# A change to a kernel

A Trainium2 kernel in raw Bass. Each change is traced through the code before it is run; then its result is given, and at the end why.

## The inputs

The reference program's inputs, by name, type and shape:

~~~text
x: float32 [128, 64, 128]
ctx_1024: float32 [128, 64, 128]
mask_1xS2_if1: int32 [1, 64]
L0_xattn_ln1_g: float32 [128]
L0_xattn_ln1_b: float32 [128]
L0_xattn_w_qkv: float32 [384, 128]
L0_xattn_w_prj1: float32 [128, 128]
L0_xattn_b_prj1: float32 [128]
L0_xattn_ln2_g: float32 [128]
L0_xattn_ln2_b: float32 [128]
L0_xattn_w_q: float32 [128, 128]
L0_xattn_w_kv: float32 [256, 128]
L0_xattn_w_prj2: float32 [128, 128]
L0_xattn_b_prj2: float32 [128]
L0_xattn_ln3_g: float32 [128]
L0_xattn_ln3_b: float32 [128]
L0_xattn_w_fc1: float32 [512, 128]
L0_xattn_b_fc1: float32 [512]
L0_xattn_w_fc2: float32 [128, 512]
L0_xattn_b_fc2: float32 [128]
L1_xattn_norm_w: float32 [128]
L1_xattn_Wq: float32 [128, 128]
L1_xattn_Wkv: float32 [256, 128]
L1_xattn_Wo: float32 [128, 128]
L2_xattn_Wqkv: float32 [128, 384]
L2_xattn_Wo1: float32 [128, 128]
L2_xattn_bo1: float32 [128]
L2_xattn_g1: float32 [128]
L2_xattn_b1: float32 [128]
L2_xattn_Wq: float32 [128, 128]
L2_xattn_Wk: float32 [128, 128]
L2_xattn_Wv: float32 [128, 128]
L2_xattn_Wo2: float32 [128, 128]
L2_xattn_bo2: float32 [128]
L2_xattn_g2: float32 [128]
L2_xattn_b2: float32 [128]
L2_xattn_W1: float32 [128, 512]
L2_xattn_bf1: float32 [512]
L2_xattn_W2: float32 [512, 128]
L2_xattn_bf2: float32 [128]
L2_xattn_g3: float32 [128]
L2_xattn_b3: float32 [128]
L3_xattn_Wqkv: float32 [128, 384]
L3_xattn_bqkv: float32 [384]
L3_xattn_Wos: float32 [128, 128]
L3_xattn_bos: float32 [128]
L3_xattn_Wq: float32 [128, 128]
L3_xattn_bq: float32 [128]
L3_xattn_Wkv: float32 [128, 256]
L3_xattn_bkv: float32 [256]
L3_xattn_Woc: float32 [128, 128]
L3_xattn_boc: float32 [128]
L3_xattn_W1: float32 [128, 512]
L3_xattn_b1: float32 [512]
L3_xattn_W2: float32 [512, 128]
L3_xattn_b2: float32 [128]
~~~

## The kernel

This version passes the check below. Parts that the changes do not touch are left out, as marked.

~~~python
from contextlib import ExitStack
import numpy as np
import concourse.bass as bass
from concourse import mybir
F32 = mybir.dt.float32
BF16 = mybir.dt.bfloat16
I32 = mybir.dt.int32
ALU = mybir.AluOpType
ACT = mybir.ActivationFunctionType
AX_X = mybir.AxisListType.X
P = 128
SEQS, LEN, DIM = 128, 64, 128
HEADS, HD = 16, 8
HID = 512
PAIRS = SEQS * LEN // P
STREAMS = 16
ROUNDS = PAIRS // STREAMS
LAYERS = 7
PER_ROUND = LAYERS * STREAMS
UNITS = PER_ROUND * ROUNDS
QUADS, SLOTS = 4, 4
HALVES = 2
HCH = HID // P
RING = 4
LAG = 1
QKV, TURN_IN, STATS = 2, 3, 4
VALUES, TURN_OUT, OUT = 2, 3, 4
MLP_TURN, UP, DOWN = 5, 6, 7
FIRST = 24
SCALE = float(HD) ** -0.5
MASKED = -1e30
MLP_H_STEP = 5
L0_SELF, L0_CROSS, L1_CROSS, L2_SELF, L2_CROSS, L3_SELF, L3_CROSS = range(LAYERS)
CROSS = {L0_CROSS, L1_CROSS, L2_CROSS, L3_CROSS}
PRE_NORM = {L0_SELF: 1e-5, L0_CROSS: 1e-5, L1_CROSS: 1e-6, L3_SELF: 1e-6, L3_CROSS: 1e-6}
POST_NORM = {L2_SELF: (0, 1e-5), L2_CROSS: (1, 1e-5)}
MLP = {L0_CROSS: 0, L2_CROSS: 1, L3_CROSS: 2}
MLP_PRE_NORM = {L0_CROSS: 1e-5, L3_CROSS: 1e-6}
MLP_POST_NORM = {L2_CROSS: (2, 1e-6)}
GELU = {L0_CROSS: ACT.Gelu, L2_CROSS: ACT.Gelu, L3_CROSS: ACT.Gelu_apprx_tanh}
MASK = {L0_SELF: 0, L2_SELF: 1, L2_CROSS: 2}
QK_BIAS = {L0_SELF: 12, L0_CROSS: 14, L3_SELF: 16, L3_CROSS: 18}
N_BIAS = 20
KV_ROW, KV_HOME = 2 * SLOTS * P, SLOTS - 1
Q_COLS, K_COLS, V_COLS = slice(0, P), slice(P, 2 * P), slice(2 * P, 3 * P)
CTX_TURN, H_TURN, ATTN_TURN, MLP_TURNED = range(4)
def stream_of(j):
    return j % STREAMS
def behind(j):
    return LAG * STREAMS * (j % 2)
def layer_of(j):
    return (j - behind(j)) % PER_ROUND // STREAMS
def round_of(j):
    return (j - behind(j)) // PER_ROUND
def in_program(n):
    return behind(n) <= n < UNITS + behind(n)
def exists(r, j):
    return not isinstance(r, int) or in_program(PER_ROUND * r + j)
def has_mlp(r, j):
    return exists(r, j) and layer_of(j) in MLP
def turns_of(n):
    return [part for part, there in ((H_TURN, in_program(n + TURN_IN)), (ATTN_TURN, in_program(n - TURN_OUT)),
                                     (MLP_TURNED, in_program(n - MLP_TURN) and layer_of(n - MLP_TURN) in MLP))
            if there]
class Norm:
    def __init__(self, sb, name, eps, steps, root):
        self.stats = sb(f"{name}_stats", [P, RING, 6])
        self.mean_var = sb(f"{name}_mean_var", [P, RING, 2])
        self.mean_sq = sb(f"{name}_mean_sq", [P, RING])
        self.var_eps = sb(f"{name}_var_eps", [P, RING])
        self.rstd = sb(f"{name}_rstd", [P, RING])
        self.normed = sb(f"{name}_normed", [P, RING, DIM])
        self.eps, self.steps, self.root = eps, steps, root
class Signal:
    def __init__(self, sem, per_layer=1, ring=1):
        self.sem = sem
        self.per_layer = [per_layer.get(layer, 0) if isinstance(per_layer, dict) else per_layer
                          for layer in range(LAYERS)]
        self.ring = ring
        self.round = STREAMS // ring * sum(self.per_layer)
        self.table = {}
    def total(self, n):
        if n not in self.table:
            self.table[n] = sum(self.per_layer[layer_of(i)] for i in range(n % self.ring, n + 1, self.ring)
                                if in_program(i))
        return self.table[n]
    def at(self, r, j, m=None):
        short = 0 if m is None else m - self.per_layer[layer_of(j)]
        if isinstance(r, int):
            return self.total(PER_ROUND * r + j) + short
        return r * self.round + (self.total(j) + short)
class PhaseSignal:
    def __init__(self, sem, happens):
        self.sem, self.happens = sem, happens
        self.table = {}
    def total(self, n):
        if n not in self.table:
            self.table[n] = sum(self.happens(i) for i in range(-STATS, n + 1))
        return self.table[n]
    def at(self, r, j):
        if isinstance(r, int):
            return self.total(PER_ROUND * r + j)
        return r * PER_ROUND + self.total(j)
def build(nc, a, out):
    ctx = ExitStack()
    with ctx:
        def sb(name, shape, dt=F32):
            return ctx.enter_context(nc.sbuf_tensor(name, shape, dt))
        def sem(name):
            return ctx.enter_context(nc.semaphore(name))
        def signal(name, per_layer=1, ring=1):
            return Signal(sem(name), per_layer, ring)
        ident = sb("ident", [P, P])
        half_ident = sb("half_ident", [P, 2, LEN], BF16)
        half_mask = sb("half_mask", [P, 2, 3, LEN], BF16)
# ... lines 116 to 151 left out
        x = sb("x", [P, STREAMS, DIM])
        x_bias = sb("x_bias", [P, STREAMS, DIM])
        ctx_t = sb("ctx_t", [P, STREAMS, P])
        qkv_rows = sb("qkv_rows", [P, RING, 3, P])
        k_slots = sb("k_slots", [P, RING, SLOTS, P])
        v_ones = sb("v_ones", [P, RING, 2, 32, HEADS // 2])
        zeros = sb("zeros", [P, KV_ROW])
        kv_dram = nc.dram_tensor("kv_dram", (RING, (P + 1) * KV_ROW), F32).ap()
        row_max = sb("row_max", [P, HEADS])
        shifted = sb("shifted", [P, 2, HALVES, 512])
        probs = sb("probs", [P, HALVES, 4, P])
        pv_sb = sb("pv_sb", [P, HALVES, P])
        recip = sb("recip", [P, HEADS])
        attn = sb("attn", [P, 2, DIM])
# ... lines 166 to 169 left out
        rope_a = sb("rope_a", [P, 2, P])
        rope_b = sb("rope_b", [P, 2, P])
        def banks(name, n=1):
            return ctx.enter_context(nc.psum_tensor(name, [P, n, 512] if n > 1 else [P, 512], F32))
# ... lines 174 to 176 left out
        ps_wide = banks("ps_wide")
        ps_turn = banks("ps_turn")
# ... lines 179 to 182 left out
        setup_mem = sem("setup_mem")
# ... lines 184 to 186 left out
        def turns_there(n):
            return 1 if turns_of(n) else 0
# ... lines 189 to 199 left out
        turns_ready = PhaseSignal(sem("turns_ready"), turns_there)
# ... lines 201 to 204 left out
        recip_done = signal("recip_done")
        attn_ready = signal("attn_ready")
        residual_done = signal("residual_done")
        mlp_residual_done = signal("mlp_residual_done", with_mlp)
# ... lines 209 to 211 left out
        pre_steps = signal("pre_steps", {n: 2 if n == L1_CROSS else 1 for n in PRE_NORM})
        rope_steps = signal("rope_steps", {L1_CROSS: 4})
        rope_ready = signal("rope_ready", {L1_CROSS: 1})
        twice = {n: 32 if n == L1_CROSS else 16 for n in range(LAYERS)}
        kv_written = [signal(f"kv_written{c}", twice, RING) for c in range(RING)]
        k_landed = [signal(f"k_landed{c}", 16, RING) for c in range(RING)]
        v_landed = [signal(f"v_landed{c}", 32, RING) for c in range(RING)]
        zeroed = sem("zeroed")
        rows_cleared = sem("rows_cleared")
        probs_ready = signal("probs_ready", HALVES)
        pv_copied = signal("pv_copied")
        turned_copied = PhaseSignal(sem("turned_copied"), turns_there)
        gelu_ready = signal("gelu_ready", with_mlp)
        rows_ready = signal("rows_ready", {n: 1 for n in range(LAYERS) if n != L1_CROSS})
        rope_v_ready = signal("rope_v_ready", {L1_CROSS: 1})
        post_rstd = signal("post_rstd", {n: 5 for n in POST_NORM})
        mlp_rstd = signal("mlp_rstd", {n: 3 for n in MLP_PRE_NORM})
# ... lines 229 to 239 left out
        x_bias_ready = signal("x_bias_ready")
        mlp_x_bias_ready = signal("mlp_x_bias_ready", with_mlp)
        def k_windows(c):
            lead = KV_HOME * P
            rows = kv_dram[c, lead:lead + P * KV_ROW].rearrange("(m x) -> m x", x=SLOTS * KV_ROW)
            return rows[:, 0:SLOTS * (KV_ROW - P)].rearrange("m (s y) -> m s y", s=SLOTS)[:, :, 0:SLOTS * P]
        def kv_rows(c):
            return kv_dram[c, 0:P * KV_ROW].rearrange("(p n x) -> p n x", n=2 * SLOTS, x=P)
        x_dram = a["x"].rearrange("(r n two) t c -> r n (two t) c", two=2, n=STREAMS)
        ctx_dram = a["ctx_1024"].rearrange("(r n two) t c -> r n (two t) c", two=2, n=STREAMS)
        out_dram = out.rearrange("(r n two) t c -> r n (two t) c", two=2, n=STREAMS)
        def of_round(dram, r, s):
            if isinstance(r, int):
                return dram[r, s]
            return dram[bass.ds(r, 1), s, :, :].rearrange("r p c -> (r p) c")
        BODY = range(FIRST, FIRST + PER_ROUND)
        LAST = range(FIRST, PER_ROUND + LAG * STREAMS + DOWN + 2)
        def rounds(eng, phase):
            for j in range(-STATS, FIRST):
                phase(0, j)
            with eng.Fori(0, ROUNDS - 1) as r:
                for j in BODY:
                    phase(r, j)
            for j in LAST:
                phase(ROUNDS - 1, j)
        def pre_source(j):
            return (x_in if layer_of(j) == L0_SELF else x)[:, stream_of(j), :]
        def turned_parts(r, j):
            if isinstance(r, int):
                return turns_of(PER_ROUND * r + j)
            return [H_TURN, ATTN_TURN] + ([MLP_TURNED] if layer_of(j - MLP_TURN) in MLP else [])
        def load_count(r, j):
            return r * 16 + 16 * (round_of(j) + 1)
        def first_round(r, j):
            return isinstance(r, int) and PER_ROUND * r + j < STREAMS + behind(j)
        def attention_x(layer):
            return post_x_ready if layer in POST_NORM else residual_done
        def last_x(layer):
            if layer in MLP:
                return mlp_post_x_ready if layer in MLP_POST_NORM else mlp_residual_done
            return attention_x(layer)
        def col(name, lo=0):
            return a[name][lo:lo + P].unsqueeze(1)
        def row(name):
            return a[name].unsqueeze(0).to_broadcast([P, DIM])
        def chunks(name, n):
            return a[name].rearrange("(n p) c -> p n c", p=P) if n > 1 else a[name]
# ... lines 287 to 299 left out
        N_FIRST = len(loads)
# ... lines 301 to 329 left out
        N_LOADS = len(loads)
        def load_constants(eng, which):
            for n in range(which, N_LOADS, 3):
                done = (first_in_pool if n < N_FIRST else consts_in_pool) if which == 2 else \
                       (first_in if n < N_FIRST else consts_in)
                eng.dma_start(*loads[n]).then_inc(done, 16)
        pool_first, pool_all = len(range(2, N_FIRST, 3)), len(range(2, N_LOADS, 3))
        def wait_first_loads(eng):
            eng.wait_ge(first_in, 16 * (N_FIRST - pool_first))
            eng.wait_ge(first_in_pool, 16 * pool_first)
        def wait_other_loads(eng):
            eng.wait_ge(consts_in, 16 * (N_LOADS - N_FIRST - (pool_all - pool_first)))
            eng.wait_ge(consts_in_pool, 16 * (pool_all - pool_first))
        def by_row(cols):
            return cols.rearrange("p (g d n) -> p g n d", n=SLOTS, d=HD)
        def by_head(cols):
            return cols.rearrange("p (g n d) -> p g n d", n=SLOTS, d=HD)
        def by_parity(cols):
            return cols.rearrange("p (e d h) -> p h e d", e=2, d=HD)
        def by_pair(cols):
            return cols.rearrange("p (h e d) -> p h e d", e=2, d=HD)
        scaled_to = [(by_row(w_q[:, 0, :]), 0), (by_row(w_k[:, 0, :]), 0), (by_parity(w_v[:, 0, :]), 0),
# ... lines 352 to 356 left out
        def setup_psum(n):
            bank = ps_scores[:, n // 4, :] if n < 4 * QUADS else ps_scores_t[:, :]
            return bank[:, (n % 4) * P:(n % 4 + 1) * P]
        N_MEM = 13
        STORED_0 = 1
        with nc.Block() as block:
            @block.sync
            def _(sp):
                load_constants(sp, 0)
                def spread(r, j):
                    c = j % RING
                    rows = kv_rows(c)
                    if layer_of(j) == L1_CROSS:
                        sp.wait_ge(rope_ready.sem, rope_ready.at(r, j))
                        sp.dma_start(rows[:, KV_HOME, :], qkv_rows[:, c, 1, :]).then_inc(kv_written[c].sem, 16)
                        sp.wait_ge(rope_v_ready.sem, rope_v_ready.at(r, j))
                        sp.dma_start(rows[:, KV_HOME + SLOTS, :], qkv_rows[:, c, 2, :]).then_inc(kv_written[c].sem, 16)
                    else:
                        sp.wait_ge(rows_ready.sem, rows_ready.at(r, j))
                        sp.dma_start(rows[:, KV_HOME::SLOTS, :], qkv_rows[:, c, 1:3, :]).then_inc(kv_written[c].sem, 16)
                    sp.wait_ge(kv_written[c].sem, kv_written[c].at(r, j))
                    sp.dma_start(k_slots[:, c, :, :], k_windows(c)).then_inc(k_landed[c].sem, 16)
                    v_home = rows[:, KV_HOME + SLOTS, :].rearrange("(b k) x -> k b x", b=2)
                    for e in range(2):
                        sp.dma_start(v_ones[64 * e:64 * e + 64, c, :, HD * e:HD * e + HD, :],
                                     v_home[:, :, 64 * e:64 * e + 64]).then_inc(v_landed[c].sem, 16)
                def load_next(r, j, n):
                    s = stream_of(j)
                    sp.wait_ge(x_bias_ready.sem, x_bias_ready.at(r, j))
                    sp.dma_start(x_in[:, s, :], of_round(x_dram, n, s)).then_inc(x_loaded[s], 16)
                    sp.wait_ge(turns_ready.sem, turns_ready.at(r, j - TURN_IN))
                    sp.dma_start(ctx_in[:, s, :], of_round(ctx_dram, n, s)).then_inc(ctx_loaded[s], 16)
                def store(r, j, n):
                    s = stream_of(j)
                    sp.wait_ge(mlp_residual_done.sem, mlp_residual_done.at(r, j))
                    sp.dma_start(of_round(out_dram, n, s), x[:, s, :]).then_inc(stored[s], 16)
                sp.wait_ge(zeroed, 1)
                for c in range(RING):
                    sp.dma_start(kv_rows(c).rearrange("p n x -> p (n x)"), zeros[:, :]).then_inc(rows_cleared, 16)
                for s in [*range(0, STREAMS, 2), *range(1, STREAMS, 2)]:
                    sp.dma_start(x_in[:, s, :], x_dram[0, s]).then_inc(x_loaded[s], 16)
                    sp.dma_start(ctx_in[:, s, :], ctx_dram[0, s]).then_inc(ctx_loaded[s], 16)
                sp.wait_ge(rows_cleared, 16 * RING)
                def phase(r, j, this, following):
                    if exists(r, j + QKV):
                        spread(r, j + QKV)
                    i = j - FIRST
                    if following is not None and i >= 0 and layer_of(i) == L0_SELF and in_program(i):
                        load_next(r, i, following)
                    i = j - DOWN - 1
                    if exists(r, i) and layer_of(i) == L3_CROSS:
                        store(r, i, this)
                for j in range(-STATS, FIRST):
                    phase(0, j, 0, None)
                with sp.Fori(0, ROUNDS - 1) as r:
                    this, following = sp.snap(r + 0), sp.snap(r + 1)
                    for j in BODY:
                        phase(r, j, this, following)
                for j in LAST:
                    phase(ROUNDS - 1, j, ROUNDS - 1, None)
                for s in range(STREAMS):
                    sp.wait_ge(stored[s], 16 * ROUNDS + STORED_0)
            @block.gpsimd
            def _(pool):
                load_constants(pool, 2)
                pool.memset(zeros[:, :], 0.0).then_inc(zeroed, 1)
                pool.memset(b_o_rows[:, L1_CROSS, :], 0.0).then_inc(setup_mem, 1)
                pool.memset(biases[:, N_BIAS - len(QK_BIAS) * 2:], 0.0).then_inc(setup_mem, 1)
                pool.memset(bias_wide[:, :], 0.0).then_inc(setup_mem, 1)
# ... lines 426 to 431 left out
                def inverse_root(r, j, norm):
                    b = j % RING
                    var = norm.mean_sq[:, b:b + 1] if layer_of(j) == L1_CROSS else norm.mean_var[:, b, 1:2]
                    pool.wait_ge(norm.steps.sem, norm.steps.at(r, j))
                    pool.tensor_tensor(norm.var_eps[:, b:b + 1], var, eps[norm.eps[layer_of(j)]][:, :],
                                       ALU.add).then_inc(norm.root.sem, 1)
                    pool.wait_ge(norm.root.sem, norm.root.at(r, j, 1))
                    pool.tensor_tensor(norm.rstd[:, b:b + 1], norm.var_eps[:, b:b + 1], minus_half[:, :],
                                       ALU.pow).then_inc(norm.root.sem, 1)
                def normalised(r, j, norm, src, rms=False):
                    b = j % RING
                    if not rms:
                        pool.tensor_tensor(norm.normed[:, b, :], src, norm.mean_var[:, b, 0:1]
                                           .to_broadcast([P, DIM]), ALU.subtract).then_inc(norm.root.sem, 1)
                        src = norm.normed[:, b, :]
                    pool.wait_ge(norm.root.sem, norm.root.at(r, j, 2 if rms else 3))
                    return pool.tensor_tensor(norm.normed[:, b, :], src, norm.rstd[:, b:b + 1]
                                              .to_broadcast([P, DIM]), ALU.mult)
                def pre_norm_end(r, j):
                    layer = layer_of(j)
                    if layer in PRE_NORM:
                        inverse_root(r, j, pre_norm)
                        normalised(r, j, pre_norm, pre_source(j), rms=layer == L1_CROSS) \
                            .then_inc(h_ready.sem, 1)
                def mlp_norm_end(r, j):
                    if layer_of(j) in MLP_PRE_NORM:
                        inverse_root(r, j, mlp_norm)
                        normalised(r, j, mlp_norm, x[:, stream_of(j), :]) \
                            .then_inc(mlp_h_ready.sem, MLP_H_STEP)
                def post_norm_end(r, j, norm, g, ready):
                    s, b = stream_of(j), j % RING
                    inverse_root(r, j, norm)
                    normalised(r, j, norm, x[:, s, :]).then_inc(norm.root.sem, 1)
                    pool.wait_ge(norm.root.sem, norm.root.at(r, j, 4))
                    pool.tensor_tensor(norm.normed[:, b, :], norm.normed[:, b, :], post_g[:, g, :],
                                       ALU.mult).then_inc(norm.root.sem, 1)
                    pool.wait_ge(norm.root.sem, norm.root.at(r, j, 5))
                    pool.tensor_tensor(x[:, s, :], norm.normed[:, b, :], post_b[:, g, :],
                                       ALU.add).then_inc(ready.sem, 1)
                def attention_bias(r, j):
                    layer, s = layer_of(j), stream_of(j)
                    if layer == L0_SELF:
                        pool.wait_ge(x_loaded[s], load_count(r, j))
                        src = x_in
                        if not first_round(r, j):
# ... lines 477 to 483 left out
                def mlp_bias(r, j):
                    layer, s = layer_of(j), stream_of(j)
                    pool.wait_ge(attention_x(layer).sem, attention_x(layer).at(r, j))
                    pool.tensor_tensor(x_bias[:, s, :], x[:, s, :], b_2_rows[:, MLP[layer], :],
                                       ALU.add).then_inc(mlp_x_bias_ready.sem, 1)
                def phase(r, j):
                    out, down = j - OUT, j - DOWN
                    if exists(r, j + 1):
                        attention_bias(r, j + 1)
                    if exists(r, down) and layer_of(down) in MLP_POST_NORM:
                        post_norm_end(r, down, mlp_post_norm, MLP_POST_NORM[layer_of(down)][0], mlp_post_x_ready)
                    if exists(r, out) and layer_of(out) in POST_NORM:
                        post_norm_end(r, out, post_norm, POST_NORM[layer_of(out)][0], post_x_ready)
                    if has_mlp(r, out):
                        mlp_norm_end(r, out)
                        mlp_bias(r, out)
                    if exists(r, j + STATS):
                        pre_norm_end(r, j + STATS)
                rounds(pool, phase)
            @block.scalar
            def _(act):
                load_constants(act, 1)
                wait_other_loads(act)
                act.wait_ge(setup_mem, N_MEM)
                act.wait_ge(setup_dve, SETUP_DVE)
                def copy_turned(r, j):
                    act.wait_ge(turns_ready.sem, turns_ready.at(r, j))
                    if exists(r, j + TURN_IN) and layer_of(j + TURN_IN) == L0_SELF:
                        nc.scalar.copy(ctx_t[:, stream_of(j + TURN_IN), :], ps_turn[:, 0:P]).then_inc(ctx_turned, 1)
                    parts = turned_parts(r, j)
                    lo, hi = parts[0], parts[-1] + 1
                    nc.scalar.copy(turned[:, lo:hi, :], ps_turn[:, lo * P:hi * P]
                                   .rearrange("p (n t) -> p n t", t=P)).then_inc(turned_copied.sem, 1)
                def copy_rows(r, j):
                    act.wait_ge(qkv_ready.sem, qkv_ready.at(r, j))
                    nc.scalar.copy(qkv_rows[:, j % RING, :, :], ps_wide[:, 0:3 * P]
                                   .rearrange("p (n t) -> p n t", t=P)).then_inc(rows_ready.sem, 1)
                def copy_rope_v(r, j):
                    act.wait_ge(qkv_ready.sem, qkv_ready.at(r, j))
                    nc.scalar.copy(qkv_rows[:, j % RING, 2, :], ps_turn[:, 0:P]).then_inc(rope_v_ready.sem, 1)
                def copy_pv(r, j):
                    act.wait_ge(pv_ready.sem, pv_ready.at(r, j))
                    nc.scalar.copy(pv_sb[:, :, :], ps_out[:, 0:256].rearrange("p (u t) -> p u t", u=2)) \
                        .then_inc(pv_copied.sem, 1)
                def gelus(r, j):
                    act.wait_ge(hidden_ready.sem, hidden_ready.at(r, j))
                    nc.scalar.activation(gelu[:, :, :], ps_wide[:, :].rearrange("p (c t) -> p c t", c=HCH),
                                         GELU[layer_of(j)]).then_inc(gelu_ready.sem, 1)
                def exps(r, j, u):
                    act.wait_ge(scores_t_ready.sem, scores_t_ready.at(r, j, u + 1))
                    nc.scalar.activation(probs[:, u, :, :], ps_scores_t[:, :]
                                         .rearrange("p (h t) -> p h t", h=4), ACT.Exp,
                                         scale=SCALE).then_inc(probs_ready.sem, 1)
                def phase(r, j):
                    if exists(r, j - VALUES):
                        copy_pv(r, j - VALUES)
                    if exists(r, j - 1):
                        exps(r, j - 1, 0)
                    if exists(r, j + QKV):
                        if layer_of(j + QKV) == L1_CROSS:
                            copy_rope_v(r, j + QKV)
                        else:
                            copy_rows(r, j + QKV)
                    if exists(r, j - 1):
                        exps(r, j - 1, 1)
                    if has_mlp(r, j - UP):
                        gelus(r, j - UP)
                    if turned_parts(r, j):
                        copy_turned(r, j)
                rounds(act, phase)
            @block.tensor
            def _(pe):
# ... lines 556 to 563 left out
                ins.then_inc(setup_pe, 1)
                pe.wait_ge(setup_dve, SETUP_WIDE)
                for i, layer in enumerate((0, 5, 6)):
                    nc.tensor.matmul(ps_turn[:, i * P:(i + 1) * P], b_v_wide[:, i, :], w_o[:, layer, :],
                                     start=True, stop=True)
                ins = nc.tensor.matmul(ps_turn[:, 384:388], order[:, :], natural_b[:, :], start=True, stop=True)
                ins.then_inc(setup_pe, 1)
                pe.wait_ge(setup_dve, SETUP_BIAS)
                nc.tensor.transpose(ps_out[:, 0:P], bias_wide[:, :], ident[:, :]).then_inc(setup_pe, 1)
                pe.wait_ge(setup_dve, SETUP_DVE)
                pe.wait_ge(setup_mem, N_MEM)
                def scores(r, j):
                    layer, c = layer_of(j), j % RING
                    if layer == L1_CROSS:
                        pe.wait_ge(rope_ready.sem, rope_ready.at(r, j))
                    pe.wait_ge(k_landed[c].sem, k_landed[c].at(r, j))
                    pe.wait_ge(shifted_ready.sem, shifted_ready.at(r, j - 1))
                    for g in range(QUADS):
                        rows = slice(32 * g, 32 * g + 32)
                        for b in range(2):
                            ins = nc.tensor.matmul(ps_scores[64 * b:64 * b + 64, g, 0:256],
                                                   qkv_rows[rows, c, 0, 64 * b:64 * b + 64],
                                                   k_slots[rows, c, :, 64 * b:64 * b + 64],
                                                   start=True, stop=layer not in MASK)
                    if layer in MASK:
                        for half in range(2):
                            for g in range(QUADS):
                                rows = slice(32 * g, 32 * g + 32)
                                for b in range(2):
                                    ins = nc.tensor.matmul(ps_scores[64 * b:64 * b + 64, g, 0:256],
                                                           half_ident[rows, half, :],
                                                           half_mask[rows, half, MASK[layer], :].unsqueeze(1)
                                                           .to_broadcast([32, SLOTS, LEN]),
                                                           start=False, stop=half == 1)
                    ins.then_inc(scores_ready.sem, 1)
                def values(r, j):
                    c = j % RING
                    pe.wait_ge(v_landed[c].sem, v_landed[c].at(r, j))
                    pe.wait_ge(attn_ready.sem, attn_ready.at(r, j - 1))
                    pe.wait_ge(probs_ready.sem, probs_ready.at(r, j))
                    for u in range(HALVES):
                        for b in range(2):
                            for h in range(4):
                                ins = nc.tensor.matmul(ps_out[32 * h:32 * h + 32,
                                                              u * P + 64 * b:u * P + 64 * b + 64],
                                                       v_ones[:, c, b, :, 4 * u + h],
                                                       probs[:, u, h, 64 * b:64 * b + 64], start=True, stop=True)
                    ins.then_inc(pv_ready.sem, 1)
                def transposes(r, j, u):
                    pe.wait_ge(shifted_ready.sem, shifted_ready.at(r, j, u + 1))
                    if u:
                        pe.wait_ge(probs_ready.sem, probs_ready.at(r, j, 1))
                    for h in range(4):
                        ins = nc.tensor.transpose(ps_scores_t[:, h * P:(h + 1) * P],
                                                  shifted[:, j % 2, u, h * P:(h + 1) * P], ident[:, :])
                    ins.then_inc(scores_t_ready.sem, 1)
                def turned_free(r, j):
                    pe.wait_ge(turned_copied.sem, turned_copied.at(r, j - 1))
                def wide_read(r, j):
                    if exists(r, j):
                        if layer_of(j) == L1_CROSS:
                            pe.wait_ge(rope_steps.sem, rope_steps.at(r, j))
                        else:
                            pe.wait_ge(rows_ready.sem, rows_ready.at(r, j))
                def qkv(r, j):
                    layer = layer_of(j)
# ... lines 630 to 649 left out
                def residuals_read(r, j):
                    pe.wait_ge(residual_done.sem, residual_done.at(r, j - OUT))
                    pe.wait_ge(mlp_residual_done.sem, mlp_residual_done.at(r, j - DOWN))
                def mlp_down(r, j):
                    pe.wait_ge(gelu_ready.sem, gelu_ready.at(r, j))
                    for c in range(HCH):
                        ins = nc.tensor.matmul(ps_turn[:, 256:384], gelu[:, c, :], w_2[:, MLP[layer_of(j)], c, :],
                                               start=c == 0, stop=c == HCH - 1)
                    ins.then_inc(mlp_y_ready.sem, 1)
                def project(r, j):
                    nc.tensor.matmul(ps_turn[:, P:2 * P], turned[:, ATTN_TURN, :], w_o[:, layer_of(j), :],
                                     start=True, stop=True).then_inc(y_ready.sem, 1)
                def pv_t(r, j):
                    pe.wait_ge(pv_copied.sem, pv_copied.at(r, j))
                    for u in range(HALVES):
                        ins = nc.tensor.transpose(ps_out[:, 256 + u * P:256 + (u + 1) * P], pv_sb[:, u, :],
                                                  ident[:, :])
                    ins.then_inc(pv_t_ready.sem, 1)
# ... lines 668 to 677 left out
                def turns(r, j):
# ... lines 679 to 681 left out
                    if has_mlp(r, j - MLP_TURN):
                        unit = j - MLP_TURN
                        layer = layer_of(unit)
                        if layer in MLP_PRE_NORM:
                            pe.wait_ge(mlp_h_ready.sem, mlp_h_ready.at(r, unit))
                            src = mlp_norm.normed[:, unit % RING, :]
                        else:
                            pe.wait_ge(attention_x(layer).sem, attention_x(layer).at(r, unit))
                            src = x[:, stream_of(unit), :]
                        ins = nc.tensor.transpose(ps_turn[:, 384:512], src, ident[:, :])
                    if exists(r, j + TURN_IN):
                        unit = j + TURN_IN
                        layer, s = layer_of(unit), stream_of(unit)
                        if layer in PRE_NORM:
                            pe.wait_ge(h_ready.sem, h_ready.at(r, unit))
                            src = pre_norm.normed[:, unit % RING, :]
                        else:
                            if layer_of(unit - STREAMS) in POST_NORM:
                                pe.wait_ge(post_x_ready.sem, post_x_ready.at(r, unit - STREAMS))
                            src = x[:, s, :]
                        if layer == L0_SELF:
                            pe.wait_ge(ctx_loaded[s], load_count(r, unit))
                            nc.tensor.transpose(ps_turn[:, 0:P], ctx_in[:, s, :], ident[:, :])
                        ins = nc.tensor.transpose(ps_turn[:, P:2 * P], src, ident[:, :])
                    if exists(r, j - TURN_OUT):
                        ins = nc.tensor.transpose(ps_turn[:, 256:384], attn[:, (j - TURN_OUT) % 2, :], ident[:, :])
                    ins.then_inc(turns_ready.sem, 1)
                def phase(r, j):
                    if exists(r, j):
                        scores(r, j)
                    if exists(r, j - VALUES):
                        values(r, j - VALUES)
                    if exists(r, j - 1):
                        transposes(r, j - 1, 0)
                    turned_free(r, j)
                    if not turned_parts(r, j - 1):
                        residuals_read(r, j - 1)
                    if has_mlp(r, j - DOWN):
                        mlp_down(r, j - DOWN)
                    if exists(r, j - OUT):
                        project(r, j - OUT)
                    if exists(r, j + QKV):
                        qkv(r, j + QKV)
                    if exists(r, j - VALUES):
                        pv_t(r, j - VALUES)
                    if exists(r, j - 1):
                        transposes(r, j - 1, 1)
                    if has_mlp(r, j - UP):
                        mlp_up(r, j - UP)
                    if turned_parts(r, j):
                        turns(r, j)
                rounds(pe, phase)
            @block.vector
            def _(dve):
                v = nc.vector
                for rows, one, zero in ((slice(0, 64), 16, 24), (slice(64, 128), 24, 16)):
                    v.memset(v_ones[rows, :, :, one:one + HD, :], 1.0).then_inc(setup_mem, 1)
                    v.memset(v_ones[rows, :, :, zero:zero + HD, :], 0.0).then_inc(setup_mem, 1)
                    v.memset(v_ones[rows, :, :, 24 - one:32 - one, :], 0.0).then_inc(setup_mem, 1)
                wait_first_loads(dve)
                for s in range(STREAMS):
                    v.memset(x[:, s, 0:1], 0.0).then_inc(stored[s], STORED_0)
                done = [0]
                def step(ins):
                    done[0] += 1
                    ins.then_inc(setup_dve, 1)
                def settle():
                    dve.wait_ge(setup_dve, done[0])
                dve.wait_ge(setup_pe, 1)
                def like(dst, src):
                    if len(dst.shape) == 2:
                        return src
                    return by_pair(src) if dst.shape[2] == 2 else by_head(src)
# ... lines 755 to 842 left out
                def mlp_norm_begin(r, j):
                    if layer_of(j) in MLP_PRE_NORM:
                        dve.wait_ge(residual_done.sem, residual_done.at(r, j))
                        dve.wait_ge(mlp_h_ready.sem, mlp_h_ready.at(r, j - RING))
                        norm_begin(r, j, mlp_norm, x[:, stream_of(j), :])
# ... lines 848 to 851 left out
                    def two(t):
                        return t.rearrange("p (b t) -> p b t", b=2)
# ... lines 854 to 857 left out
                                        ALU.mult).then_inc(rope_steps.sem, 1)
                def rope_sum(r, j):
                    dve.wait_ge(rope_steps.sem, rope_steps.at(r, j))
                    v.tensor_tensor(qkv_rows[:, j % RING, 0:2, :], rope_a[:, :, :], rope_b[:, :, :],
                                    ALU.add).then_inc(rope_ready.sem, 1)
                def maxima(r, j):
                    dve.wait_ge(scores_ready.sem, scores_ready.at(r, j))
                    v.tensor_reduce(row_max[:, :].rearrange("p (g n) -> p g n", n=SLOTS),
                                    ps_scores[:, :, 0:256].rearrange("p g (n k) -> p g n k", k=LEN),
                                    AX_X, ALU.max).then_inc(max_done.sem, 1)
                def shift(r, j, u):
                    dve.wait_ge(max_done.sem, max_done.at(r, j))
                    v.tensor_tensor(shifted[:, j % 2, u, :].rearrange("p (g n k) -> p g n k", n=SLOTS, k=LEN),
                                    ps_scores[:, 2 * u:2 * u + 2, 0:256].rearrange("p g (n k) -> p g n k", k=LEN),
                                    row_max[:, 8 * u:8 * u + 8].rearrange("p (g n) -> p g n", n=SLOTS).unsqueeze(3)
                                    .to_broadcast([P, 2, SLOTS, LEN]), ALU.subtract).then_inc(shifted_ready.sem, 1)
                def normalise(r, j):
                    dve.wait_ge(pv_t_ready.sem, pv_t_ready.at(r, j))
                    view = ps_out[:, 256:512].rearrange("p (h w e d) -> p h w e d", w=2, e=2, d=HD)
                    v.reciprocal(recip[:, :].rearrange("p (h e) -> p h e", e=2),
                                 view[:, :, 1, :, 0]).then_inc(recip_done.sem, 1)
                    dve.wait_ge(recip_done.sem, recip_done.at(r, j))
                    v.tensor_tensor(attn[:, j % 2, :].rearrange("p (h e d) -> p h e d", e=2, d=HD), view[:, :, 0, :, :],
                                    recip[:, :].rearrange("p (h e) -> p h e", e=2).unsqueeze(3)
                                    .to_broadcast([P, HEADS // 2, 2, HD]), ALU.mult).then_inc(attn_ready.sem, 1)
                def residual(r, j):
                    layer, s = layer_of(j), stream_of(j)
# ... lines 885 to 905 left out
                def phase(r, j):
                    rope = exists(r, j + QKV) and layer_of(j + QKV) == L1_CROSS
                    if exists(r, j):
                        maxima(r, j)
                        shift(r, j, 0)
                    if has_mlp(r, j - DOWN):
                        mlp_residual(r, j - DOWN)
                    if exists(r, j - OUT):
                        residual(r, j - OUT)
                    if rope:
                        rope_products(r, j + QKV)
                    if exists(r, j):
                        shift(r, j, 1)
                    if exists(r, j - VALUES):
                        normalise(r, j - VALUES)
                    if rope:
                        rope_sum(r, j + QKV)
                    if has_mlp(r, j - OUT):
                        mlp_norm_begin(r, j - OUT)
                    if exists(r, j + STATS):
                        pre_norm_begin(r, j + STATS)
                rounds(dve, phase)
SETUP_RAW_T = 8
SETUP_WIDE = SETUP_RAW_T + 9 + 11 + 4 + 3
SETUP_BIAS = SETUP_WIDE + 4 + 12 + 10 + 1 + 11 + 1 + 3
SETUP_DVE = SETUP_BIAS + 3 + 7
# ... lines 932 to 934 left out
    half = HD // 2
# ... lines 936 to 946 left out
def kernel(**inputs):
# ... lines 948 to 951 left out
    for name, value in {**inputs, **constants()}.items():
        value = np.ascontiguousarray(value)
        arrays[f"in_{name}"] = value
        aps[name] = nc.dram_tensor(f"in_{name}", value.shape, mybir.dt.from_np(value.dtype),
                                   kind="ExternalInput").ap()
    out = nc.dram_tensor("out_0", (SEQS, LEN, DIM), F32, kind="ExternalOutput").ap()
# ... lines 958 to 961 left out
~~~

## The check

Each version is built for the chip and then run in the instruction-level simulator with its race detector on. The run must end, and the outputs must be finite and agree with the reference within bounds. A version can fail by a data race, a semaphore race, a deadlock, NaN or inf, wrong values, a read of memory that it has not written, or a refusal by the build. The simulator fills memory that was never written with NaN and refuses most reads of bytes that still belong to an earlier tile.

## Change 1, to the kernel above

~~~diff
--- before.py
+++ after.py
@@ -22,8 +22,10 @@
 HALVES = 2
 HCH = HID // P
 RING = 4
+FAR = 8
+V_COLUMNS = 4 * HD
 LAG = 1
-QKV, TURN_IN, STATS = 2, 3, 4
+QKV, TURN_IN, STATS = 3, 4, 5
 VALUES, TURN_OUT, OUT = 2, 3, 4
 MLP_TURN, UP, DOWN = 5, 6, 7
 FIRST = 24
@@ -41,7 +43,7 @@
 MASK = {L0_SELF: 0, L2_SELF: 1, L2_CROSS: 2}
 QK_BIAS = {L0_SELF: 12, L0_CROSS: 14, L3_SELF: 16, L3_CROSS: 18}
 N_BIAS = 20
-KV_ROW, KV_HOME = 2 * SLOTS * P, SLOTS - 1
+K_ROW, K_HOME = SLOTS * P, (SLOTS - 1) * P
 Q_COLS, K_COLS, V_COLS = slice(0, P), slice(P, 2 * P), slice(2 * P, 3 * P)
 CTX_TURN, H_TURN, ATTN_TURN, MLP_TURNED = range(4)
 def stream_of(j):
@@ -152,11 +154,12 @@
         x = sb("x", [P, STREAMS, DIM])
         x_bias = sb("x_bias", [P, STREAMS, DIM])
         ctx_t = sb("ctx_t", [P, STREAMS, P])
-        qkv_rows = sb("qkv_rows", [P, RING, 3, P])
+        qk_rows = sb("qk_rows", [P, RING, 2, P])
+        v_rows = sb("v_rows", [P, FAR, 2, HEADS // 2, V_COLUMNS])
         k_slots = sb("k_slots", [P, RING, SLOTS, P])
-        v_ones = sb("v_ones", [P, RING, 2, 32, HEADS // 2])
-        zeros = sb("zeros", [P, KV_ROW])
-        kv_dram = nc.dram_tensor("kv_dram", (RING, (P + 1) * KV_ROW), F32).ap()
+        v_ones = sb("v_ones", [P, FAR, 2, HEADS // 2, V_COLUMNS])
+        zeros = sb("zeros", [P, K_ROW])
+        k_dram = nc.dram_tensor("k_dram", (RING, (P + 1) * K_ROW), F32).ap()
         row_max = sb("row_max", [P, HEADS])
         shifted = sb("shifted", [P, 2, HALVES, 512])
         probs = sb("probs", [P, HALVES, 4, P])
@@ -212,17 +215,16 @@
         pre_steps = signal("pre_steps", {n: 2 if n == L1_CROSS else 1 for n in PRE_NORM})
         rope_steps = signal("rope_steps", {L1_CROSS: 4})
         rope_ready = signal("rope_ready", {L1_CROSS: 1})
-        twice = {n: 32 if n == L1_CROSS else 16 for n in range(LAYERS)}
-        kv_written = [signal(f"kv_written{c}", twice, RING) for c in range(RING)]
+        k_written = [signal(f"k_written{c}", 16, RING) for c in range(RING)]
         k_landed = [signal(f"k_landed{c}", 16, RING) for c in range(RING)]
-        v_landed = [signal(f"v_landed{c}", 32, RING) for c in range(RING)]
+        v_landed = [signal(f"v_landed{c}", 64, FAR) for c in range(FAR)]
         zeroed = sem("zeroed")
         rows_cleared = sem("rows_cleared")
         probs_ready = signal("probs_ready", HALVES)
         pv_copied = signal("pv_copied")
         turned_copied = PhaseSignal(sem("turned_copied"), turns_there)
         gelu_ready = signal("gelu_ready", with_mlp)
-        rows_ready = signal("rows_ready", {n: 1 for n in range(LAYERS) if n != L1_CROSS})
+        rows_ready = signal("rows_ready", {n: 2 for n in range(LAYERS) if n != L1_CROSS})
         rope_v_ready = signal("rope_v_ready", {L1_CROSS: 1})
         post_rstd = signal("post_rstd", {n: 5 for n in POST_NORM})
         mlp_rstd = signal("mlp_rstd", {n: 3 for n in MLP_PRE_NORM})
@@ -240,11 +242,15 @@
         x_bias_ready = signal("x_bias_ready")
         mlp_x_bias_ready = signal("mlp_x_bias_ready", with_mlp)
         def k_windows(c):
-            lead = KV_HOME * P
-            rows = kv_dram[c, lead:lead + P * KV_ROW].rearrange("(m x) -> m x", x=SLOTS * KV_ROW)
-            return rows[:, 0:SLOTS * (KV_ROW - P)].rearrange("m (s y) -> m s y", s=SLOTS)[:, :, 0:SLOTS * P]
-        def kv_rows(c):
-            return kv_dram[c, 0:P * KV_ROW].rearrange("(p n x) -> p n x", n=2 * SLOTS, x=P)
+            rows = k_dram[c, K_HOME:K_HOME + P * K_ROW]
+            return bass.AP(tensor=rows.tensor, offset=rows.offset,
+                           ap=[[SLOTS * K_ROW, P // SLOTS], [K_ROW - P, SLOTS], [1, SLOTS * P]])
+        def k_rows(c):
+            return k_dram[c, 0:P * K_ROW].rearrange("(p x) -> p x", x=K_ROW)
+        def v_pairs(f):
+            wide = v_rows[:, f, :, :, :]
+            step = wide.ap[1][0] + HD
+            return bass.AP(tensor=wide.tensor, offset=wide.offset, ap=[wide.ap[0], [step, 2], wide.ap[2], [1, HD]])
         x_dram = a["x"].rearrange("(r n two) t c -> r n (two t) c", two=2, n=STREAMS)
         ctx_dram = a["ctx_1024"].rearrange("(r n two) t c -> r n (two t) c", two=2, n=STREAMS)
         out_dram = out.rearrange("(r n two) t c -> r n (two t) c", two=2, n=STREAMS)
@@ -345,7 +351,7 @@
         def by_head(cols):
             return cols.rearrange("p (g n d) -> p g n d", n=SLOTS, d=HD)
         def by_parity(cols):
-            return cols.rearrange("p (e d h) -> p h e d", e=2, d=HD)
+            return cols.rearrange("p (e h d) -> p h e d", e=2, d=HD)
         def by_pair(cols):
             return cols.rearrange("p (h e d) -> p h e d", e=2, d=HD)
         scaled_to = [(by_row(w_q[:, 0, :]), 0), (by_row(w_k[:, 0, :]), 0), (by_parity(w_v[:, 0, :]), 0),
@@ -363,23 +369,26 @@
             @block.sync
             def _(sp):
                 load_constants(sp, 0)
+                def rows_out(r, j):
+                    c, f = j % RING, j % FAR
+                    rope = layer_of(j) == L1_CROSS
+                    if rope:
+                        sp.wait_ge(rope_ready.sem, rope_ready.at(r, j))
+                    else:
+                        sp.wait_ge(rows_ready.sem, rows_ready.at(r, j, 1))
+                    sp.dma_start(k_rows(c)[:, K_HOME:], qk_rows[:, c, 1, :]).then_inc(k_written[c].sem, 16)
+                    if rope:
+                        sp.wait_ge(rope_v_ready.sem, rope_v_ready.at(r, j))
+                    else:
+                        sp.wait_ge(rows_ready.sem, rows_ready.at(r, j))
+                    for e in range(2):
+                        for b in range(2):
+                            sp.dma_start(v_ones[64 * e:64 * e + 64, f, b, :, :], v_rows[64 * b:64 * b + 64, f, e, :, :]) \
+                                .then_inc(v_landed[f].sem, 16)
                 def spread(r, j):
                     c = j % RING
-                    rows = kv_rows(c)
-                    if layer_of(j) == L1_CROSS:
-                        sp.wait_ge(rope_ready.sem, rope_ready.at(r, j))
-                        sp.dma_start(rows[:, KV_HOME, :], qkv_rows[:, c, 1, :]).then_inc(kv_written[c].sem, 16)
-                        sp.wait_ge(rope_v_ready.sem, rope_v_ready.at(r, j))
-                        sp.dma_start(rows[:, KV_HOME + SLOTS, :], qkv_rows[:, c, 2, :]).then_inc(kv_written[c].sem, 16)
-                    else:
-                        sp.wait_ge(rows_ready.sem, rows_ready.at(r, j))
-                        sp.dma_start(rows[:, KV_HOME::SLOTS, :], qkv_rows[:, c, 1:3, :]).then_inc(kv_written[c].sem, 16)
-                    sp.wait_ge(kv_written[c].sem, kv_written[c].at(r, j))
+                    sp.wait_ge(k_written[c].sem, k_written[c].at(r, j))
                     sp.dma_start(k_slots[:, c, :, :], k_windows(c)).then_inc(k_landed[c].sem, 16)
-                    v_home = rows[:, KV_HOME + SLOTS, :].rearrange("(b k) x -> k b x", b=2)
-                    for e in range(2):
-                        sp.dma_start(v_ones[64 * e:64 * e + 64, c, :, HD * e:HD * e + HD, :],
-                                     v_home[:, :, 64 * e:64 * e + 64]).then_inc(v_landed[c].sem, 16)
                 def load_next(r, j, n):
                     s = stream_of(j)
                     sp.wait_ge(x_bias_ready.sem, x_bias_ready.at(r, j))
@@ -392,14 +401,16 @@
                     sp.dma_start(of_round(out_dram, n, s), x[:, s, :]).then_inc(stored[s], 16)
                 sp.wait_ge(zeroed, 1)
                 for c in range(RING):
-                    sp.dma_start(kv_rows(c).rearrange("p n x -> p (n x)"), zeros[:, :]).then_inc(rows_cleared, 16)
+                    sp.dma_start(k_rows(c), zeros[:, :]).then_inc(rows_cleared, 16)
                 for s in [*range(0, STREAMS, 2), *range(1, STREAMS, 2)]:
                     sp.dma_start(x_in[:, s, :], x_dram[0, s]).then_inc(x_loaded[s], 16)
                     sp.dma_start(ctx_in[:, s, :], ctx_dram[0, s]).then_inc(ctx_loaded[s], 16)
                 sp.wait_ge(rows_cleared, 16 * RING)
                 def phase(r, j, this, following):
+                    if exists(r, j + QKV - 1):
+                        spread(r, j + QKV - 1)
                     if exists(r, j + QKV):
-                        spread(r, j + QKV)
+                        rows_out(r, j + QKV)
                     i = j - FIRST
                     if following is not None and i >= 0 and layer_of(i) == L0_SELF and in_program(i):
                         load_next(r, i, following)
@@ -450,6 +461,8 @@
                 def pre_norm_end(r, j):
                     layer = layer_of(j)
                     if layer in PRE_NORM:
+                        if isinstance(r, int):
+                            pool.wait_ge(turns_ready.sem, turns_ready.at(r, j - RING - TURN_IN))
                         inverse_root(r, j, pre_norm)
                         normalised(r, j, pre_norm, pre_source(j), rms=layer == L1_CROSS) \
                             .then_inc(h_ready.sem, 1)
@@ -516,11 +529,14 @@
                                    .rearrange("p (n t) -> p n t", t=P)).then_inc(turned_copied.sem, 1)
                 def copy_rows(r, j):
                     act.wait_ge(qkv_ready.sem, qkv_ready.at(r, j))
-                    nc.scalar.copy(qkv_rows[:, j % RING, :, :], ps_wide[:, 0:3 * P]
-                                   .rearrange("p (n t) -> p n t", t=P)).then_inc(rows_ready.sem, 1)
+                    nc.scalar.copy(qk_rows[:, j % RING, :, :], ps_wide[:, 0:2 * P].rearrange("p (n t) -> p n t", t=P)) \
+                        .then_inc(rows_ready.sem, 1)
+                    nc.scalar.copy(v_pairs(j % FAR), ps_wide[:, V_COLS].rearrange("p (e h d) -> p e h d", e=2, d=HD)) \
+                        .then_inc(rows_ready.sem, 1)
                 def copy_rope_v(r, j):
                     act.wait_ge(qkv_ready.sem, qkv_ready.at(r, j))
-                    nc.scalar.copy(qkv_rows[:, j % RING, 2, :], ps_turn[:, 0:P]).then_inc(rope_v_ready.sem, 1)
+                    nc.scalar.copy(v_pairs(j % FAR), ps_turn[:, 0:P].rearrange("p (e h d) -> p e h d", e=2, d=HD)) \
+                        .then_inc(rope_v_ready.sem, 1)
                 def copy_pv(r, j):
                     act.wait_ge(pv_ready.sem, pv_ready.at(r, j))
                     nc.scalar.copy(pv_sb[:, :, :], ps_out[:, 0:256].rearrange("p (u t) -> p u t", u=2)) \
@@ -579,26 +595,26 @@
                     pe.wait_ge(k_landed[c].sem, k_landed[c].at(r, j))
                     pe.wait_ge(shifted_ready.sem, shifted_ready.at(r, j - 1))
                     for g in range(QUADS):
-                        rows = slice(32 * g, 32 * g + 32)
+                        of_g = slice(32 * g, 32 * g + 32)
                         for b in range(2):
                             ins = nc.tensor.matmul(ps_scores[64 * b:64 * b + 64, g, 0:256],
-                                                   qkv_rows[rows, c, 0, 64 * b:64 * b + 64],
-                                                   k_slots[rows, c, :, 64 * b:64 * b + 64],
+                                                   qk_rows[of_g, c, 0, 64 * b:64 * b + 64],
+                                                   k_slots[of_g, c, :, 64 * b:64 * b + 64],
                                                    start=True, stop=layer not in MASK)
                     if layer in MASK:
                         for half in range(2):
                             for g in range(QUADS):
-                                rows = slice(32 * g, 32 * g + 32)
+                                of_g = slice(32 * g, 32 * g + 32)
                                 for b in range(2):
                                     ins = nc.tensor.matmul(ps_scores[64 * b:64 * b + 64, g, 0:256],
-                                                           half_ident[rows, half, :],
-                                                           half_mask[rows, half, MASK[layer], :].unsqueeze(1)
+                                                           half_ident[of_g, half, :],
+                                                           half_mask[of_g, half, MASK[layer], :].unsqueeze(1)
                                                            .to_broadcast([32, SLOTS, LEN]),
                                                            start=False, stop=half == 1)
                     ins.then_inc(scores_ready.sem, 1)
                 def values(r, j):
-                    c = j % RING
-                    pe.wait_ge(v_landed[c].sem, v_landed[c].at(r, j))
+                    f = j % FAR
+                    pe.wait_ge(v_landed[f].sem, v_landed[f].at(r, j))
                     pe.wait_ge(attn_ready.sem, attn_ready.at(r, j - 1))
                     pe.wait_ge(probs_ready.sem, probs_ready.at(r, j))
                     for u in range(HALVES):
@@ -606,7 +622,7 @@
                             for h in range(4):
                                 ins = nc.tensor.matmul(ps_out[32 * h:32 * h + 32,
                                                               u * P + 64 * b:u * P + 64 * b + 64],
-                                                       v_ones[:, c, b, :, 4 * u + h],
+                                                       v_ones[:, f, b, 4 * u + h, :],
                                                        probs[:, u, h, 64 * b:64 * b + 64], start=True, stop=True)
                     ins.then_inc(pv_ready.sem, 1)
                 def transposes(r, j, u):
@@ -734,10 +750,9 @@
             @block.vector
             def _(dve):
                 v = nc.vector
-                for rows, one, zero in ((slice(0, 64), 16, 24), (slice(64, 128), 24, 16)):
-                    v.memset(v_ones[rows, :, :, one:one + HD, :], 1.0).then_inc(setup_mem, 1)
-                    v.memset(v_ones[rows, :, :, zero:zero + HD, :], 0.0).then_inc(setup_mem, 1)
-                    v.memset(v_ones[rows, :, :, 24 - one:32 - one, :], 0.0).then_inc(setup_mem, 1)
+                for e in range(2):
+                    for at, value in ((HD - HD * e, 0.0), (2 * HD + HD * e, 1.0), (3 * HD - HD * e, 0.0)):
+                        v.memset(v_rows[:, :, e, :, at:at + HD], value).then_inc(setup_mem, 1)
                 wait_first_loads(dve)
                 for s in range(STREAMS):
                     v.memset(x[:, s, 0:1], 0.0).then_inc(stored[s], STORED_0)
@@ -858,7 +873,7 @@
                                         ALU.mult).then_inc(rope_steps.sem, 1)
                 def rope_sum(r, j):
                     dve.wait_ge(rope_steps.sem, rope_steps.at(r, j))
-                    v.tensor_tensor(qkv_rows[:, j % RING, 0:2, :], rope_a[:, :, :], rope_b[:, :, :],
+                    v.tensor_tensor(qk_rows[:, j % RING, :, :], rope_a[:, :, :], rope_b[:, :, :],
                                     ALU.add).then_inc(rope_ready.sem, 1)
                 def maxima(r, j):
                     dve.wait_ge(scores_ready.sem, scores_ready.at(r, j))
~~~

### Trace

1. The diff, in order.
 - Constants: `FAR = 8`, `V_COLUMNS = 32`; `QKV, TURN_IN, STATS` become 3, 4, 5. `K_ROW = 512`, `K_HOME = 384`.
 - Buffers: `qkv_rows` splits into `qk_rows` (4 slots) and `v_rows` (8 slots); `v_ones` has 8 slots, pair-major; `zeros` and the DRAM scratch hold K only.
 - Semaphores: `k_written` 16 per unit, `v_landed` 8 x 64, `rows_ready` 2 per unit.
 - Access patterns: `k_windows`, `k_rows`, `v_pairs`; `by_parity` becomes (e h d).
 - Sync: `rows_out` one phase before `spread`; V goes SBUF to SBUF.
 - GpSimd: a `turns_ready` wait in `pre_norm_end` when `r` is an int.
 - ScalarE: two copies per unit. TensorE: renamed operands. VectorE: six memsets, now on `v_rows`; `rope_sum` writes `qk_rows`.

2. `k_windows` by numbers. Partition p = 4m+s starts at 384 + 2048m + 384s = 512p + 384 - 128s. Slot n = s is therefore the home cell 384..511 of row p. For n > s the read ends below offset 768, that is below cell 256 of the next row, which is zero. The last element is 384 + 31*2048 + 3*384 + 511 = 65535, inside the cleared 128*512 = 65536. Every byte is written: zeros by the setup DMA (`rows_cleared` awaited), the home by `rows_out` (`k_written` awaited).

3. `v_pairs`. `wide` has free steps 256, 32, 1; the e step is 264, so e=0 lands in columns 0..7 and e=1 in 8..15. The last element is 264 + 224 + 7 = 495 of 512. Memsets: e=0 zeroes 8..15, sets 16..23 to one, zeroes 24..31; e=1 zeroes 0..7, sets 24..31 to one, zeroes 16..23. The rows are [V,0,1,0] and [0,V,0,1], the old columns exactly. All 32 columns have a writer.

4. Do the V DMAs place keys properly? `v_ones[64e.., f, b]` takes `v_rows[64b.., f, e]`: partition becomes 64e+key, which matches `probs` after the transpose, where each 128-column chunk is two heads of 64 keys. Four DMAs cover both e and both b. `v_ones[:, f, b, 4u+h, :]` is [128, 32], giving 32 output partitions as before. The new (e h d) order agrees with the copies' "(e h d)". The uses of `by_parity` in 352 to 356 are left out; the printed weight uses the helper.

5. Are the constant columns ready when sync reads them? Sync waits on `rows_ready` or `rope_v_ready`, both from ScalarE, which first waits `setup_mem` at `N_MEM`. The six memsets keep the count at 13.

6. Reuse of 4-slot buffers with QKV = 3. Unit 8 overwrites unit 4's slot. `copy_rows(8)` waits `qkv_ready(8)`, issued in TensorE phase 5, after `scores(4)` of phase 4. The Trainium skill's TensorE page states that matmuls complete in program order, so those reads are over. `scores(4)` had waited `k_landed`, so the K DMAs of unit 4 are finished as well. The L1_CROSS path follows `rope_steps`, `rope_ready`; `rope_products` is partly left out.

7. Reuse of 8-slot buffers. Unit 8 meets unit 0: `values(0)` is in phase 2 after `v_landed`, `qkv(8)` in phase 5. Both the DMA reads of `v_rows` and the matmul reads of `v_ones` precede. Closed.

8. Semaphore counts. `v_landed` round = 16//8*7*64 = 896; for j=23 the total is 64, for j=135 it is 15*64 = 960, a difference of 896. The wait takes the full four DMAs, as the DMA page requires, and the next unit on that semaphore starts only after `values`. `rows_ready.at(r, j, 1)` is total - 1, the first copy; ScalarE is FIFO. `wide_read` uses the full total, so both reads of `ps_wide` are covered.

9. Sync order: phase -3 has `rows_out(0)`, phase -2 `spread(0)`. `scores(j)` in phase j needs `spread(j)` of phase j-2, which needs `rows_out(j)` of phase j-3. Sync's waits point only at earlier or same-phase ScalarE work, with no cycle.

10. Is `pre_norm.normed` overwritten too soon? Unit j writes in phase j-5; unit j-4 is transposed in phase j-8. In the loop VectorE phase j-5 runs `maxima(j-5)`, waiting on TensorE phase j-5, before the statistics that GpSimd awaits. That orders it. At startup unit 4 writes in phase -1, where no `maxima` exists; the new wait is `turns_ready.at(0, -4)` = 1, unit 0's transpose. For unit 0 it is 0. TensorE phase j-8 needs only earlier GpSimd phases. No deadlock. `pre_norm_begin`'s own guard on the statistics is left out.

11. `PhaseSignal` and `turns_of` with TURN_IN even. The only missing early phases are -5, -3, -1, 1, so total(n) = n+2 from n=2, linear long before phase 23. `load_next` for i=0 waits 112r+1, reached at phase 112r-1 for r > 0, while sync is at 112r+24.

12. Can the parts be non-contiguous? At n=451, unit 455 exists (H), 448 does not (ATTN), 446 is L3_CROSS (MLP). The copy spans 128:512, including 256:384 with no fresh transpose. That region was written by `mlp_down(444)` in phase 451, earlier in TensorE order, so it is defined and ordered by `turns_ready`. The copied ATTN part would feed `project` of unit 448 in phase 452, which does not exist. `project(447)`, the earlier reader of that part, precedes `turns`. Harmless. The wait in `turns` for residual reads is left out.

13. Neighbouring phases: `qkv(j+3)` reads the H part copied in phase j-1, the same one-phase gap as QKV 2 with TURN_IN 3. Early odd phases 3..11 copy only ATTN and leave H alone.

14. Space: `v_rows` +16384, `qk_rows` -2048, `v_ones` +8192, `zeros` -2048 bytes, net 20 KiB; the full sum cannot be formed. The Scalar operand has three free dimensions and a legal partition step.

15. Weighing: no printed line fails. The riskiest new access is the earlier write of `pre_norm.normed` for unit 4, closed by the added `turns_ready` wait and in the loop by `maxima`. Residual doubt lies in the omitted setup and norm guards. The forecast is a pass.

Verdict before the run: it passes the check (chance of passing: 86 in 100).

### Result

The version failed with a data race.

~~~text
RaceCondition: Single-core race (core 0)
READ(attn) without proper synchronization with prior op WRITE(attn) which is DVE instruction #125, but this READ is only synchronized with DVE instructions through #123.
Prior Instruction I-27831 : DVE TensorTensor wait:S[recip_done]>=1 out=[dt.float32@attn_set:[[256, 128], [1, 128]]] in=[dt.float32@ps_out_set+256:[[512, 128], [32, 8], [1, 16]], dt.float32@recip_set:[[16, 128], [1, 16], [0, 8]]] op=AluOpType.mult  update:S[attn_ready]++1
Current Instruction I-11334 :  PE Matmult wait:S[mlp_residual_done]>=0 out=[dt.float32@ps_turn_set+256:[[512, 128], [1, 128]]] in=[dt.float32@ident_set:[[128, 128], [1, 128]], dt.float32@attn_set:[[256, 128], [1, 128]]] start_tensor_calc=True stop_tensor_calc=True is_transpose=True tile_size=(128, 128) tile_position=(0, 0)  update:S[turns_ready]++1
~~~

## Trying a fix

The message: the TensorE transpose in `turns` reads `attn` after synchronizing with VectorE only through #123; VectorE's write, #125, is the second half of `normalise`. `recip_done` at 1 identifies unit 0, written in VectorE phase 2 and transposed in phase 3. The usual cover is `values` waiting `attn_ready` of the preceding unit, but unit 1 is not in the program. With `TURN_IN` 3, phase 3 also awaited `h_ready` of unit 6, whose statistics followed `normalise(0)`. `TURN_IN` 4 names absent unit 7, so that cover is gone, as it is for units 2 to 8. In the tail, unit 449 in phase 452 likewise lacks units 450, 456 and an MLP unit 447. The transpose needs its own `attn_ready` wait; placed in `turns`, one line covers every such phase.

~~~diff
--- before.py
+++ after.py
@@ -721,4 +721,5 @@
                         ins = nc.tensor.transpose(ps_turn[:, P:2 * P], src, ident[:, :])
                     if exists(r, j - TURN_OUT):
+                        pe.wait_ge(attn_ready.sem, attn_ready.at(r, j - TURN_OUT))
                         ins = nc.tensor.transpose(ps_turn[:, 256:384], attn[:, (j - TURN_OUT) % 2, :], ident[:, :])
                     ins.then_inc(turns_ready.sem, 1)
~~~

The count of `attn_ready` at unit j-3 is reached by exactly the write that the transpose reads. `normalise(j-3)` sits in VectorE phase j-1 and awaits `pv_t_ready` from TensorE phase j-1, so waiting in phase j closes no cycle. No buffer or increment changes, and the loop count follows the same rule as the wait in `values`. What remains is another cover lost through the parity of `TURN_IN`, likely only in left-out guards. Chance of passing: 84 in 100.

The patched version passed the check.

The run confirms that an `attn_ready` wait before the ATTN transpose closes the race; the patched version was not run on a chip. It cures the fault and gives up no overlap: where `values` runs, it has already awaited that count. The tail example rests in part on left-out lines, and the message does not report it. If `turns` calls `residuals_read(r, j)`, as the message's `mlp_residual_done` wait suggests, that call does not cover unit 449 in phase 452: unit 448 is not in the program, so the `residual_done` count ends with `residual(447)`, which precedes `normalise(449)` in VectorE phase 451.

## Why change 1 failed

The deciding rule is in the Trainium skill's overview: engines run independently and synchronise only through semaphores. Before the change, the start-up reads of `attn` were protected only through the statistics of a later unit, which `h_ready` carried to TensorE. STATS = 5 alone weakens that cover: unit 6's statistics move to VectorE phase 1, ahead of `normalise(0)`. A chip could therefore transpose stale or unwritten `attn`; this was not run there.

The trace in hindsight. No step traced `attn`. Step 13 came closest: "Early odd phases 3..11 copy only ATTN and leave H alone" found the phases that lose the H transpose, but asked only whether H data survived. It did not ask what orders the ATTN transpose after its writer.

Step 12 tested the parts only for a gap at n = 451. Step 15's "no printed line fails" is thus false.

Step 2 also miscounts: with n - s = 3 the slot covers offsets 768 to 895 from the start of row p, so it ends at cell 383 of the next row, not "below offset 768". Those cells are still zero, so its conclusion stands.

Step 9's "Sync's waits point only at earlier or same-phase ScalarE work" is false as well: for L1_CROSS `rows_out` waits on `rope_ready`, which VectorE raises in `rope_sum`, and `load_next` and `store` wait on GpSimd, TensorE and VectorE. No cycle follows from these waits, since the patched version ran to its end.

To carry over. When a change moves pipeline stages whose parity decides which units exist, list for each start-up and tail phase the reads whose only ordering is a wait inside another, conditional call. Check that the call still happens there, and that the producer still precedes whatever carried the order.
